# A change to a kernel

A Trainium2 kernel in raw Bass. Each change is traced through the code before it is run; then its result is given, and at the end why.

## The inputs

From the reference program:

~~~python
kernel_name = 'mk_seq_postln_d1_jaxref_r8_e687d2'
_drawn_inputs = setup_inputs
def setup_inputs(seed: int=0):
    np.random.seed(seed)
    _w = jnp.asarray
    def _L0_attn_setup():
        import jax, jax.numpy as jnp
        import numpy as np
        DIM = 128
        HEADS = 16
        HEAD_DIM = DIM // HEADS
        FEAT = 32
        B, N = (4, 512)
        def _elu1(x):
            return jnp.where(x > 0, x + 1.0, jnp.exp(x))
        key = jax.random.key(seed)
        k_x, k_qkv, k_proj, k_wo, k_bo = jax.random.split(key, 5)
        x = jax.random.normal(k_x, (B, N, DIM), dtype=jnp.float32)
        w_qkv = jax.random.normal(k_qkv, (DIM, 3 * DIM), dtype=jnp.float32) * (1.0 / np.sqrt(DIM))
        proj_matrix = jax.random.normal(k_proj, (HEADS, HEAD_DIM, FEAT), dtype=jnp.float32) * (1.0 / np.sqrt(HEAD_DIM))
        w_out = jax.random.normal(k_wo, (DIM, DIM), dtype=jnp.float32) * (1.0 / np.sqrt(DIM))
        b_out = jax.random.normal(k_bo, (DIM,), dtype=jnp.float32) * 0.01
        return {'x': x, 'w_qkv': w_qkv, 'proj_matrix': proj_matrix, 'w_out': w_out, 'b_out': b_out}
    _L0_attn_in = _L0_attn_setup()
    def _L0_ffn_setup():
        import jax, jax.numpy as jnp
        import numpy as np
        B, S, H, F, E = (4, 256, 128, 512, 8)
        key = jax.random.key(seed)
        ks = jax.random.split(key, 8)
        s = 1.0 / np.sqrt(H)
        sf = 1.0 / np.sqrt(F)
        return {'x': jax.random.normal(ks[0], (B, S, H), jnp.float32), 'wr': jax.random.uniform(ks[1], (H, E), jnp.float32, -s, s), 'br': jax.random.uniform(ks[2], (E,), jnp.float32, -s, s), 'w1': jax.random.uniform(ks[3], (E, H, F), jnp.float32, -s, s), 'b1': jax.random.uniform(ks[4], (E, F), jnp.float32, -s, s), 'w2': jax.random.uniform(ks[5], (E, F, H), jnp.float32, -sf, sf), 'b2': jax.random.uniform(ks[6], (E, H), jnp.float32, -sf, sf)}
    _L0_ffn_in = _L0_ffn_setup()
    _d = {'L0_attn_x': _L0_attn_in['x'], 'L0_attn_w_qkv': _L0_attn_in['w_qkv'], 'L0_attn_proj_matrix': _L0_attn_in['proj_matrix'], 'L0_attn_w_out': _L0_attn_in['w_out'], 'L0_attn_b_out': _L0_attn_in['b_out'], 'L0_ffn_wr': _L0_ffn_in['wr'], 'L0_ffn_br': _L0_ffn_in['br'], 'L0_ffn_w1': _L0_ffn_in['w1'], 'L0_ffn_b1': _L0_ffn_in['b1'], 'L0_ffn_w2': _L0_ffn_in['w2'], 'L0_ffn_b2': _L0_ffn_in['b2']}
    _x0 = _d['L0_attn_x']
    _d['L0_attn_x'] = jax.random.normal(jax.random.fold_in(jax.random.key(seed), 1), (4, 1024, 128), dtype=_x0.dtype)
    del _x0
    return _d
def setup_inputs(seed=0):
    import zlib
    import numpy as np
    out = dict(_drawn_inputs(seed))
    spreads = {}
    factors = {'L0_ffn_b1': 3.144}
    for name, (base, spread) in spreads.items():
        noise = np.random.default_rng([zlib.crc32(name.encode()), seed]).standard_normal(out[name].shape)
        drawn = base * np.exp(spread * noise) if base else spread * noise
        out[name] = jnp.asarray(drawn.astype(out[name].dtype))
    for name, factor in factors.items():
        out[name] = (out[name] * factor).astype(out[name].dtype)
    return out
~~~

## The kernel

This version passes the check below. Parts that the changes do not touch are left out, as marked.

~~~python
from contextlib import ExitStack
import concourse.bass as bass
from concourse import mybir
F32 = mybir.dt.float32
F32R = mybir.dt.float32r
BF16 = mybir.dt.bfloat16
I32 = mybir.dt.int32
ALU = mybir.AluOpType
ACT = mybir.ActivationFunctionType
AX = mybir.AxisListType
ENG = mybir.EngineType
P = 128
LN_EPS = 1e-5
DEN_EPS = 1e-8
def build(nc, x, w_qkv, proj, w_out, b_out, wr, br, w1, b1, w2, b2, out):
    B, N, D = x.shape
    H, HD, F = proj.shape
    E, _, FF = w1.shape
    T = B * N // P
    TB = N // P
    GT = 4
    G = T // GT
    NF = H * F
    C = NF // P
    HC = H // C
    CD = HC * HD
    FC = FF // P
# ... lines 28 to 31 left out
    assert D == P and C * P == NF and GT * P == 512 and FF == 512 and E == 8
# ... lines 33 to 37 left out
    with ctx:
        def sb(name, shape, dt=F32):
            return ctx.enter_context(nc.sbuf_tensor(name, shape, dt))
        def sem(name):
            return ctx.enter_context(nc.semaphore(name))
        pair = [ctx.enter_context(nc.psum_tensor(f"pair{i}", [P, 1024], F32)) for i in range(3)]
        bank = [pair[i // 2][:, (i % 2) * 512:(i % 2 + 1) * 512] for i in range(6)]
        bank += [ctx.enter_context(nc.psum_tensor(f"bank{i}", [P, 512], F32)) for i in range(6, 8)]
        ident = sb("ident", [P, P])
        before = sb("before", [P, P], BF16)
        ones_bf = sb("ones_bf", [P, P], BF16)
        head_mask = sb("head_mask", [P, H])
        wqkv_sb = sb("wqkv_sb", [P, 3 * D])
        proj_sb = sb("proj_sb", [P, F])
        proj_diag = sb("proj_diag", [P, H, F])
        wT = sb("wT", [P, 2, P])
        wq_part = sb("wq_part", [P, 2, NF], F32R)
        wkv_part = sb("wkv_part", [P, 2, NF + D + E], F32R)
        mean_of = sb("mean_of", [P, P])
# ... lines 57 to 68 left out
        wr_sb = sb("wr_sb", [P, E])
        br_sb = sb("br_sb", [P, E])
        WB = 6
        w1_slot = sb("w1_slot", [P, WB, FF])
        WX = FF + D + FC
        w2_sb = sb("w2_sb", [P, E * WX])
        w2_parts = w2_sb[:, :].rearrange("p (e x) -> p e x", e=E)
        b1_rows = sb("b1_rows", [E * FC, P])
# ... lines 77 to 79 left out
        x_all = sb("x_all", [P, T, D])
        xT_all = sb("xT_all", [P, 2, T * P], F32R)
        KB = 4
        kfeat = sb("kfeat", [P, KB, NF])
        VB = 2 * GT
        ksum = sb("ksum", [P, 2, NF])
# ... lines 86 to 144 left out
        xs_more = x_all[:, :, :].rearrange("p t d -> p (t d)")[:, 0:(NT - XS) * RW].rearrange("p (t w) -> p t w", w=RW)
# ... lines 146 to 156 left out
        proj_in = sem("proj_in")
        wr_in = sem("wr_in")
# ... lines 159 to 162 left out
        b1_turned = sem("b1_turned")
        b1_ready = sem("b1_ready")
# ... lines 165 to 174 left out
        w_feat_pre = sem("w_feat_pre")
        w_high = sem("w_high")
        w_low = sem("w_low")
        wr_mean = sem("wr_mean")
# ... lines 179 to 187 left out
        x_turned = sem("x_turned")
        xT_high = sem("xT_high")
        xT_low = sem("xT_low")
# ... lines 191 to 255 left out
        def reach(eng, s, count):
            if not isinstance(count, int) or count > 0:
                eng.wait_ge(s, count)
# ... lines 259 to 267 left out
        def product(out, weights, moving, spans, start=True):
            for w, m in ((0, 0), (0, 1), (1, 0)):
                for to, of in spans:
                    last = nc.tensor.matmul(out[:, to], weights[:, w, :], moving[:, m, of], start=(start and w + m == 0), stop=(w == 1))
            return last
        HALF = NF // 2
        UT, UB = T // 2, TB // 2
        def pair_sums(u):
            return u - (u + 1) // UB if u > 0 else 0
        def summed(u):
            return u % UB < UB - 1
        kv_spans = [(slice(0, HALF), slice(0, HALF)), (slice(512, 512 + HALF + D + E), slice(HALF, NF + D + E))]
        keys = [pair[i][:, :].rearrange("p (a f) -> p a f", a=2)[:, :, 0:HALF] for i in range(3)]
        values = [pair[i][:, 512 + HALF:512 + HALF + D + E] for i in range(3)]
        kvT_part = [pair[i][:, HALF:512] for i in range(3)]
        kv_bank, xT_bank = bank[6], bank[7]
        def kvT_pair(b):
            return ((b + 1) * TB + 4) % 3 if b < B - 1 else 2
        kexp = qexp
        hT = qfeat[:, 0, 2:4, :]
        q_bank = [bank[7], bank[0], bank[1], bank[2]]
        num_bank, den_bank = bank[3], bank[6]
        o_tiles = pair[2][:, :].rearrange("p (a f) -> p a f", a=2)[:, :, 0:2 * (D + E)].rearrange("p a (i f) -> p a i f", i=2)
        def rank_slots(g):
            return bank[5 if g < G - 3 else 7][:, 384:384 + (GT + 1) * E]
        xs_bank, h_bank, y_bank = bank[0], [bank[1], bank[2]], [bank[3], bank[6], bank[4], bank[5]]
        GA, GB = 4, 6
        NA, NB = [-((E * (P - 1) - g * GT * P) // P) for g in (GA, GB)]
        assert NA < XS < NB < NT and (NT - XS) * RW <= T * D and (NB - XS) * RW <= 2 * GT * D
        BATCHES = [range(i, i + 4) for i in range(0, 20, 4)] + [range(i, i + 3) for i in range(20, 29, 3)] + [range(29, 31), range(31, 33), range(33, 36)]
        ALONE = BATCHES[-1][-1] + 1
        assert ALONE == NT - 3
        LAST_OF = {tiles[-1]: j for j, tiles in enumerate(BATCHES)}
        NORMALISED_IN = {8: 0, 10: 1, 13: 2, 16: 3, 20: 4, 23: 5, 26: 6, 29: 7, 31: 8, 33: 9}
        STORED_FIRST = (2, 3, 3, 3, 3, 3, 3, 2, 1, 2, 3)
        def row_slot(t):
            return xs[:, t, :] if t < XS else xs_more[:, t - XS, :]
        block = ctx.enter_context(nc.Block())
        @block.sync
        def _(sp):
# ... lines 308 to 315 stand in the diff
            sp.dma_start(b1_rows[:, :], b1.rearrange("e (c p) -> (e c) p", p=P)).then_inc(b1_in, 16)
            load_x(1)
            sp.dma_start(bout_sb[:, :], b_out.rearrange("(a d) -> a d", a=1).to_broadcast([P, D])).then_inc(const_in, 16)
            sp.dma_start(br_sb[:, :], br.rearrange("(a d) -> a d", a=1).to_broadcast([P, E])).then_inc(const_in, 16)
            for g in range(2, G):
                load_x(g)
            empty_rows = sorted_rows.rearrange("(p n c r) w -> n p c (r w)", n=NPF, c=PC, r=PR)
            def prefill(n):
                sp.dma_start(empty_rows[n], pad_rows[:, :, :].rearrange("p r w -> p (r w)").unsqueeze(1).to_broadcast([P, PC, PR * RW])
                             ).then_inc(prefilled, 16)
            sp.wait_ge(pads_ready, 1)
            for n in range(NPF):
                prefill(n)
            for c in range(FC):
                sp.dma_start(w2_parts[:, :, c * D:(c + 1) * D], w2[:, c * P:(c + 1) * P, :].rearrange("e p h -> p e h")
                             ).then_inc(ffn_in, 16)
            sp.dma_start(w2_parts[:, :, FF:FF + D], b2.unsqueeze(0).to_broadcast([P, E, D])).then_inc(ffn_in, 16)
            w1_pieces = w1.rearrange("e h (c d) -> (e h c) d", d=P)
            def load_rows(t):
                reach(sp, xs_turned, t - XS + 1)
                at = offset(sp, ENG.SP, row_tab, t, E * CAP - P)
                sp.dma_start(row_slot(t), sorted_rows[bass.ds(at, P), :]).then_inc(xs_loaded[t % XS], 16)
            def load_weights(t):
                reach(sp, hid_pre, t - WB + 1)
                at = offset(sp, ENG.SP, e_tab, t, (E - 1) * FF, TAB_E)
                sp.dma_start(w1_slot[:, t % WB, :], w1_pieces[bass.ds(at, FF), :].rearrange("(p c) d -> p (c d)", c=FC)
                             ).then_inc(w1_loaded[t % WB], 16)
            for t in range(4):
                load_weights(t)
            for i in range(XR):
                sp.wait_ge(scattered[i], 16 * GT * len(range(i, GA, XR)))
            for t in range(4):
                load_rows(t)
            for t in range(4, WB):
                load_weights(t)
            for t in range(4, NA):
                load_rows(t)
            for t in range(WB, NA + 2):
                load_weights(t)
            for i in range(XR):
                sp.wait_ge(scattered[i], 16 * GT * len(range(i, GB, XR)))
            sp.wait_ge(res_ready, 2)
# ... lines 358 to 363 left out
            for i in range(XR):
                sp.wait_ge(scattered[i], 16 * GT * G // XR)
            sp.wait_ge(res_ready, G)
# ... lines 367 to 370 left out
            sp.wait_ge(stored, 16 * NT)
        @block.gpsimd
        def _(pool):
# ... lines 374 to 376 left out
            g_.memset(ident[:, :], 1.0).then_inc(zeroed, 1)
            g_.memset(head_mask[:, :], 1.0).then_inc(zeroed, 1)
            g_.memset(mean_of[:, :], 1.0 / D)
# ... lines 380 to 384 left out
            g_.affine_select(out=ident[:, :], in_=ident[:, :], compare_op=ALU.is_equal, fill=0.0, base=0,
                             pattern=[[-1, P]], channel_multiplier=1).then_inc(ident_ready, 1)
            g_.affine_select(out=head_mask[:, :], in_=head_mask[:, :], compare_op=ALU.is_ge, fill=0.0, base=0,
                             pattern=[[-HD, H]], channel_multiplier=1).then_inc(zeroed, 1)
# ... lines 389 to 391 left out
            g_.affine_select(out=head_mask[:, :], in_=head_mask[:, :], compare_op=ALU.is_ge, fill=0.0, base=HD - 1,
                             pattern=[[HD, H]], channel_multiplier=-1).then_inc(mask_ready, 1)
# ... lines 394 to 418 left out
            def residual_base(g):
                tiles = slice(g * GT, (g + 1) * GT)
                pool.wait_ge(x_turned, (g + 1) * GT)
                g_.tensor_tensor(x_all[:, tiles, :], x_all[:, tiles, :],
                                 bout_sb[:, :].unsqueeze(1).to_broadcast([P, GT, D]), ALU.add).then_inc(xb_done, 1)
            def score_base(g):
                tiles = slice(g * GT, (g + 1) * GT)
# ... lines 426 to 428 left out
                g_.tensor_tensor(x_score[:, tiles, :], vals[:, at:at + GT, D:D + E],
                                 bout_score[:, :].unsqueeze(1).to_broadcast([P, GT, E]), ALU.add).then_inc(xw_ready, 1)
            def inverse_deviation(g):
                par = g % 2
                pool.wait_ge(ve_ready, g + 1)
                reach(pool, x1_ready, g - 1)
# ... lines 435 to 443 left out
            def scatter(g, tiles):
# ... lines 445 to 450 left out
                for i in tiles:
# ... lines 452 to 460 left out
            def inverse_deviations(j):
                at = slice(BATCHES[j][0], BATCHES[j][-1] + 1)
# ... lines 463 to 469 left out
            def pair_sum(u):
                n = pair_sums(u)
                pool.wait_ge(k_done, 2 * u + 2)
                reach(pool, ksum_added, n - 1)
                at = 2 * u % KB
                g_.tensor_tensor(ksum[:, n % 2, :], kfeat[:, at, :], kfeat[:, at + 1, :], ALU.add).then_inc(ksum_ready, 1)
            for u in range(UT):
                if summed(u):
                    pair_sum(u)
                if u % 2:
                    score_base(u // 2)
            pool.wait_ge(const_in, 16 * 2)
            for g in range(G):
                residual_base(g)
            for s in range(G):
                group_step(s)
            scatter(G - 4, range(GT))
            token_numbers(G - 2)
            inverse_deviation(G - 2)
            scatter(G - 3, range(0, 2))
            token_numbers(G - 1)
            inverse_deviation(G - 1)
            scatter(G - 3, range(2, GT))
            scatter(G - 2, range(GT))
            scatter(G - 1, range(GT))
            inverse_deviations(0)
            for j, tiles in enumerate(BATCHES):
                half = STORED_FIRST[j]
                for t in tiles[0:half]:
                    store(t)
                if j + 1 < len(BATCHES):
                    inverse_deviations(j + 1)
                for t in tiles[half:]:
                    store(t)
            for t in range(ALONE, NT):
                store(t)
        @block.tensor
        def _(pe):
            mm = nc.tensor.matmul
            def keep_awake(n):
                for _ in range(n):
                    mm(bank[5][:, :], ones_bf[:, :], share[:, :].to_broadcast([P, 512]), start=True, stop=True)
            pe.wait_ge(ones_ready, 1)
            keep_awake(4)
            pe.wait_ge(ident_ready, 1)
# ... lines 515 to 546 stand in the diff
                    heads = slice(k * CD, (k + 1) * CD)
                    last = mm(kv_bank[heads, a * P:(a + 1) * P], weights(heads), feats[:, k * P:(k + 1) * P],
                              start=start, stop=stop, skip_group_check=True)
                return last
            def add_kv(t):
# ... lines 552 to 557 stand in the diff
                    add_to(1, lambda heads: ones_kv[:, :], kfeat[:, t % KB, :], False, False)
                add_to(0, lambda heads: vals[:, t % VB, heads], kfeat[:, t % KB, :], t % TB == 0, t % TB == TB - 1).then_inc(kv_added, 1)
            def add_pair_sum(u):
                n = pair_sums(u)
                pe.wait_ge(ksum_ready, n + 1)
                add_to(1, lambda heads: ones_kv[:, :], ksum[:, n % 2, :], False, False).then_inc(ksum_added, 1)
            def turn_kv(b):
                pe.wait_ge(kvT_kept, b + 1)
                pe.wait_ge(k_done, min((b + 1) * TB + 2, T))
                for a in range(2):
# ... lines 568 to 578 stand in the diff
                mm(bank[4][:, P:P + E], woutT[:, :], wr_mid[:, :], start=True, stop=True)
                mm(bank[4][:, P + E:P + 2 * E], bout_col[:, :].to_broadcast([P, P]), wr_mid[:, :], start=True, stop=True).then_inc(wout_pre, 1)
            def q_chunk(g, k):
                n = g * C + k
                reach(pe, q_done, n - QB + 1)
                if n in (1, 2):
                    pe.wait_ge(k_done, T - 1)
                    pe.wait_ge(v_ready, T - 1)
                mm(q_bank[n % QB][:, :], ones_bf[:, :], share[:, :].to_broadcast([P, 512]), start=True, stop=False)
                product(q_bank[n % QB], wq_part[:, :, k * P:(k + 1) * P], xT_all[:, :, g * 512:(g + 1) * 512],
                        [(slice(0, 512), slice(0, 512))], start=False).then_inc(q_pre, 1)
            turn_group(0)
            other_weights()
            pe.wait_ge(pool_consts, 1)
            for u in range(UT + 3):
                if u == UT + 2:
                    q_chunk(0, 2)
                if u > UB and u % UB == 2:
                    turn_kv(u // UB - 1)
                if 0 <= u < UT:
                    keys_values(2 * u)
# ... lines 600 to 605 stand in the diff
                    if u == UT:
                        q_chunk(0, 0)
                    add_kv(2 * u - 2)
                    if (u - 1) % UB:
                        add_pair_sum(u - 2)
                    if u == UT:
                        q_chunk(0, 1)
                    add_kv(2 * u - 1)
            def attend(g):
                b = g * GT // TB
                pe.wait_ge(q_done, C * (g + 1))
                pe.wait_ge(kv_kept, B)
                reach(pe, attnT_ready, g)
                for a, done in ((1, den_pre), (0, attn_pre)):
                    for k in range(C):
                        heads = slice(k * CD, (k + 1) * CD)
                        at = (b * 2 + a) * D + k * CD
                        last = mm((den_bank, num_bank)[a == 0][heads, :], kv_diag[:, at:at + CD], qfeat[:, g % 2, k, :],
                                  start=True, stop=True, skip_group_check=True)
                    last.then_inc(done, 1)
            def stay_awake(n, out):
                for _ in range(n):
                    mm(out, ones_bf[:, :], share[:, :].to_broadcast([P, 512]), start=True, stop=True)
            def project(g):
                pe.wait_ge(attnT_ready, g + 1)
                reach(pe, res_ready, g)
                reach(pe, mid_ready, g)
                for i in range(GT):
                    last = mm(o_tiles[:, i // 2, i % 2, :], attnT[:, g % 2, i * P:(i + 1) * P], wout_sb[:, :],
                              start=True, stop=True)
                last.then_inc(out_pre, 1)
            def ranks(g):
                pe.wait_ge(onehot_ready, g + 1)
                reach(pe, next_ready, g)
                reach(pe, row_ready, g)
                if g < G - 3:
                    pe.wait_ge(mid_ready, g + 2)
                mm(rank_slots(g), before[:, :], onehot[:, :, :].rearrange("p i e -> p (i e)"), start=True, stop=False)
                for i in range(GT):
                    last = mm(rank_slots(g)[:, (i + 1) * E:(GT + 1) * E], ones_bf[:, :],
# ... lines 646 to 661 left out
            def weights_of(t):
                w_at[t] = offset(pe, ENG.PE, w_tab, t, (E - 1) * WX)
                if t == 0:
                    pe.wait_ge(ffn_in, 16 * (FC + 1))
            def turn(t):
                pe.wait_ge(xs_loaded[t % XS], 16 * (t // XS + 1))
                reach(pe, xsT_ready, t)
                nc.tensor.transpose(xs_bank[:, 0:P], row_slot(t)[:, 0:D], ident[:, :]).then_inc(xs_turned, 1)
            def up(t):
                pe.wait_ge(xsT_ready, t + 1)
                pe.wait_ge(w1_loaded[t % WB], 16 * (t // WB + 1))
                reach(pe, hT_ready, FC * (t - 1))
                for k in range(FC):
                    last = mm(h_bank[t % 2][:, k * P:(k + 1) * P], w1_slot[:, t % WB, k * P:(k + 1) * P], xsT[:, t % 2, :],
                              start=True, stop=True)
                last.then_inc(hid_pre, 1)
            def down(t):
# ... lines 679 to 683 left out
                reach(pe, yx_ready, t - 3)
                for k in range(FC):
                    pe.wait_ge(hT_ready, FC * t + k + 1)
                    last = mm(y_bank[t % 4][:, 0:D], hT[:, t % 2, k * P:(k + 1) * P],
                              w2_sb[:, bass.ds(w_at[t] + k * D, D)], start=(k == 0), stop=(k == FC - 1))
                last.then_inc(y_pre, 1)
            def tile_step(s):
                if s + 2 < NT:
                    turn(s + 2)
                    weights_of(s + 2)
                if s + 1 < NT:
                    up(s + 1)
                down(s)
            for s in range(G):
                group_step(s)
            pe.wait_ge(q_done, C * (G - 1) + 2)
            stay_awake(12, bank[0])
            project(G - 2)
            attend(G - 1)
            ranks(G - 3)
            stay_awake(3, bank[2])
            turn(0)
            weights_of(0)
            stay_awake(6, bank[2])
            up(0)
            turn(1)
            weights_of(1)
            stay_awake(6, bank[2])
            project(G - 1)
            up(1)
            turn(2)
            weights_of(2)
            down(0)
            ranks(G - 2)
            up(2)
            turn(3)
            weights_of(3)
            down(1)
            ranks(G - 1)
            up(3)
            turn(4)
            weights_of(4)
            down(2)
            for s in range(3, NT):
                tile_step(s)
# ... lines 729 to 743 stand in the diff
            def exp_keys(t):
                act.wait_ge(kv_pre, t + 1)
                reach(act, k_done, t - 2)
                e = kexp[:, t % 3, :].rearrange("p (a f) -> p a f", a=2)
                if t % 2:
                    a_.activation(e, keys[t % 3], ACT.Relu, bias=zero[:, :], scale=-1.0).then_inc(k_neg, 1)
                    act.wait_ge(k_neg, t // 2 + 1)
                    a_.activation(kexp[:, t % 3, :], kexp[:, t % 3, :], ACT.Exp, bias=zero[:, :], scale=-1.0).then_inc(k_exp, 1)
                else:
                    a_.activation(e, keys[t % 3], ACT.Exp).then_inc(k_exp, 1)
            def keep_values(t):
                if t >= VB:
                    act.wait_ge(kv_added, t - VB + 1)
                    act.wait_ge(xw_ready, (t - VB) // GT + 1)
                a_.copy(vals[:, t % VB, :], values[t % 3]).then_inc(v_ready, 1)
            def keep_kvT(b):
                act.wait_ge(kv_added, (b + 1) * TB)
                reach(act, kvT_turned, b)
                a_.copy(kvT[:, :], kv_bank[:, 0:2 * P]).then_inc(kvT_kept, 1)
            def exp_q(g, k):
                n = g * C + k
                act.wait_ge(q_pre, n + 1)
                reach(act, q_done, n - QB + 1)
# ... lines 767 to 775 stand in the diff
                if u == UT + 1:
                    exp_q(0, 0)
                    exp_q(0, 1)
                if u > UB and u % UB == 1:
                    keep_kvT(u // UB - 1)
                if 0 <= u < UT:
# ... lines 782 to 787 stand in the diff
                act.wait_ge(den_pre, g + 1)
                reach(act, rden_ready, g - 1)
                a_.activation(den_inv[:, g % 2, :], den_bank[:, :], ACT.Ln, bias=den_eps[:, :]).then_inc(log_ready, 1)
                act.wait_ge(log_ready, g + 1)
                a_.activation(den_inv[:, g % 2, :], den_inv[:, g % 2, :], ACT.Exp, bias=zero[:, :], scale=-1.0).then_inc(inv_ready, 1)
            def layer_norm(g):
                par = g % 2
                act.wait_ge(shift_ready, g + 1)
                act.wait_ge(number_ready, g + 1)
                for i in range(GT):
                    last = a_.activation(x1[:, g % XR, i, 0:D], res[:, par, i, :], ACT.Identity,
                                         bias=shift[:, par, i:i + 1], scale=rstd[:, par, i:i + 1])
                last.then_inc(x1_ready, 1)
            def group_step(s):
                if 0 < s < G:
                    exp_q(s, 0)
                    exp_q(s, 1)
                if s < G:
                    exp_q(s, 2)
                if 0 <= s - 3 < G:
                    layer_norm(s - 3)
                if 0 <= s - 1 < G:
                    inverse(s - 1)
                if s < G:
                    exp_q(s, 3)
            w_at = {}
            def keep_rows(t):
                act.wait_ge(xs_turned, t + 1)
                reach(act, hid_pre, t - 1)
                a_.copy(xsT[:, t % 2, :], xs_bank[:, 0:P]).then_inc(xsT_ready, 1)
                w_at[t] = offset(act, ENG.Activation, w_tab, t, (E - 1) * WX)
            def gelu(t):
                if t == 0:
                    act.wait_ge(b1_ready, 1)
                    act.wait_ge(attn_pre, G)
                reach(act, y_pre, t - 1)
                act.wait_ge(hid_pre, t + 1)
                for k in range(FC):
                    a_.activation(hT[:, t % 2, k * P:(k + 1) * P], h_bank[t % 2][:, k * P:(k + 1) * P], ACT.Gelu,
                                  bias=w2_sb[:, bass.ds(w_at[t] + (FF + D + k), 1)]).then_inc(hT_ready, 1)
            def tile_step(s):
                if s + 2 < NT:
                    keep_rows(s + 2)
                if s + 1 < NT:
                    gelu(s + 1)
            for s in range(G):
                group_step(s)
            layer_norm(G - 3)
            inverse(G - 1)
            keep_rows(0)
            a_.preload_act_table_set("gelu_and_others")
            gelu(0)
            keep_rows(1)
            layer_norm(G - 2)
            gelu(1)
            keep_rows(2)
            gelu(2)
            keep_rows(3)
            layer_norm(G - 1)
            gelu(3)
            keep_rows(4)
            for s in range(3, NT):
                tile_step(s)
            a_.preload_act_table_set("natural_log_exp_and_others")
            def inverse_deviation(n, tiles):
                at = slice(tiles[0] - ALONE, tiles[-1] + 1 - ALONE)
                act.wait_ge(mv3_ready, tiles[-1] + 1)
                a_.activation(log3[:, at], mv3[:, tiles[0]:tiles[-1] + 1, 1], ACT.Ln, bias=ln_eps[:, :]).then_inc(log3_ready, 1)
                act.wait_ge(log3_ready, n + 1)
                a_.activation(inv3[:, at], log3[:, at], ACT.Exp, bias=zero[:, :], scale=-0.5).then_inc(inv3_ready, 1)
            inverse_deviation(0, (NT - 3, NT - 2))
            inverse_deviation(1, (NT - 1,))
        @block.vector
        def _(dve):
            v = nc.vector
            dve.wait_ge(mask_ready, 1)
            dve.wait_ge(proj_in, 16)
            v.tensor_tensor(proj_diag[:, :, :], proj_sb[:, :].unsqueeze(1).to_broadcast([P, H, F]),
                            head_mask[:, :].unsqueeze(2).to_broadcast([P, H, F]), ALU.mult).then_inc(proj_ready, 1)
# ... lines 867 to 876 stand in the diff
            v.tensor_copy(wkv_part[:, 0, NF + D:NF + D + E], wr_mid[:, :]).then_inc(wr_high, 1)
# ... lines 878 to 886 stand in the diff
                e, f, k = [a.rearrange("p (a f) -> p a f", a=2) if a is not keys[t % 3] else a
                           for a in (kexp[:, t % 3, :], kfeat[:, t % KB, :], keys[t % 3])]
                dve.wait_ge(k_exp, t + 1)
                if t % 2 == 0:
                    v.tensor_scalar(kexp[:, t % 3, :], kexp[:, t % 3, :], 1.0, None, ALU.min).then_inc(k_min, 1)
                    dve.wait_ge(k_min, t // 2 + 1)
                if t > TB and t % TB == 4:
                    keep_kv(t // TB - 1)
                reach(dve, kv_added, t - KB + 1)
                if t >= KB and summed((t - KB) // 2):
                    dve.wait_ge(ksum_ready, pair_sums((t - KB) // 2) + 1)
                dve.wait_ge(v_ready, t + 1)
                if t % 2:
                    v.scalar_tensor_tensor(f, k, 0.0, e, ALU.max, ALU.add).then_inc(k_done, 1)
                else:
                    v.scalar_tensor_tensor(f, k, 1.0, e, ALU.add, ALU.max).then_inc(k_done, 1)
            def keep_kv(b):
# ... lines 904 to 914 stand in the diff
            dve.wait_ge(pool_consts, 1)
            dve.wait_ge(const_in, 16 * 2)
            for u in range(UT):
# ... lines 918 to 923 stand in the diff
                n = g * C + k
                dve.wait_ge(q_exp, n + 1)
                reach(dve, attn_pre, g - 1)
                v.scalar_tensor_tensor(qfeat[:, g % 2, k, :], q_bank[n % QB][:, :], 1.0, qexp[:, (n + 2) % QB, :],
                                       ALU.max, ALU.min).then_inc(q_done, 1)
            q_features(0, 0)
            q_features(0, 1)
            keep_kv(B - 1)
            def newton_first(g):
                dve.wait_ge(inv_ready, g + 1)
                v.scalar_tensor_tensor(newton[:, :], den_bank[:, :], DEN_EPS, den_inv[:, g % 2, :],
                                       ALU.add, ALU.mult).then_inc(newton_ready, 1)
            def newton_second(g):
                dve.wait_ge(newton_ready, g + 1)
                v.scalar_tensor_tensor(newton[:, :], newton[:, :], 2.0, den_inv[:, g % 2, :],
                                       ALU.subtract, ALU.mult).then_inc(rden_ready, 1)
            def normalise(g):
                dve.wait_ge(rden_ready, g + 1)
                dve.wait_ge(attn_pre, g + 1)
                reach(dve, out_pre, g - 1)
                v.scalar_tensor_tensor(attnT[:, g % 2, :], num_bank[:, :], -1.0, newton[:, :],
                                       ALU.mult, ALU.mult).then_inc(attnT_ready, 1)
            def add_x(g):
                dve.wait_ge(out_pre, g + 1)
                dve.wait_ge(xb_done, g + 1)
                reach(dve, x1_ready, g - 1)
                v.tensor_tensor(res[:, g % 2, :, :].rearrange("p (a i) d -> p a i d", a=2), o_tiles[:, :, :, 0:D],
                                x_all[:, g * GT:(g + 1) * GT, :].rearrange("p (a i) d -> p a i d", a=2), ALU.add).then_inc(res_ready, 1)
            def add_x_score(g):
                dve.wait_ge(xw_ready, g + 1)
                v.tensor_tensor(mid_score[:, g % 2, :, :].rearrange("p (a i) d -> p a i d", a=2), o_tiles[:, :, :, D:D + E],
                                x_score[:, g * GT:(g + 1) * GT, :].rearrange("p (a i) d -> p a i d", a=2),
                                ALU.add).then_inc(mid_ready, 1)
            def statistics(g, i):
                dve.wait_ge(res_ready, g + 1)
                v.bn_stats(stats[:, i, :], res[:, g % 2, i, :]).then_inc(stats_ready, 1)
            def moments(g, i):
                dve.wait_ge(stats_ready, GT * g + i + 1)
                v.bn_aggr(mean_var[:, g % 2, i, :], stats[:, i, :]).then_inc(mv_ready, 1)
            def add_epsilon(g):
                dve.wait_ge(mv_ready, GT * (g + 1))
                v.tensor_scalar(var_eps[:, g % 2, :], mean_var[:, g % 2, :, 1], LN_EPS, None, ALU.add).then_inc(ve_ready, 1)
            def shift_of(g):
                par = g % 2
                dve.wait_ge(rstd_ready, g + 1)
                reach(dve, x1_ready, g - 1)
# ... lines 970 to 993 left out
            def choose(g):
                dve.wait_ge(tops_counted, g + 1)
                reach(dve, rank_pre, g)
# ... lines 997 to 1000 left out
            def row_numbers(g):
                dve.wait_ge(rank_pre, g + 1)
                reach(dve, next_ready, g)
# ... lines 1004 to 1069 left out
            def used_rows(start):
                tab().tensor_tensor(used_i[:, :], next_row[0:1, :], start[0:1, :], ALU.subtract).then_inc(tab_step, 1)
# ... lines 1072 to 1075 left out
            def ends_passed(ends, tiles, n):
                tab().tensor_tensor(past[:, tiles, :], tile_no[:, tiles].unsqueeze(2).to_broadcast([1, n, E - 1]),
                                    ends[:, 1:E].unsqueeze(1).to_broadcast([1, n, E - 1]), ALU.is_ge).then_inc(tab_step, 1)
            def experts_of(tiles):
                tab().tensor_reduce(t_expert[:, tiles], past[:, tiles, :], AX.X, ALU.add).then_inc(tab_step, 1)
            def jumps_of(tiles, n):
                tab().tensor_tensor(past_jump[:, tiles, :], past[:, tiles, :],
                                    jump[:, :].unsqueeze(1).to_broadcast([1, n, E - 1]), ALU.mult).then_inc(tab_step, 1)
            def sum_jumps(tiles):
                tab().tensor_reduce(t_jump[:, tiles], past_jump[:, tiles, :], AX.X, ALU.add).then_inc(tab_step, 1)
            def first_weights_of(tiles):
                tab().tensor_scalar(e_tab[:, tiles], t_expert[:, tiles], float(FF), None, ALU.mult).then_inc(tab_step, 1)
            def offsets_of(tiles):
                tab().tensor_scalar(w_tab[:, tiles], t_expert[:, tiles], float(WX), None, ALU.mult).then_inc(tab_step, 1)
# ... lines 1090 to 1094 left out
            def add_bias(t):
                row = row_slot(t)[:, 0:D]
                dve.wait_ge(yx_ready, t + 1)
                v.tensor_tensor(row, row, w2_sb[:, bass.ds(w_at[t] + FF, D)], ALU.add).then_inc(res3_ready, 1)
# ... lines 1099 to 1104 left out
            def add_row_epsilon(t):
                tiles = BATCHES[LAST_OF[t]]
                at = slice(tiles[0], t + 1)
                dve.wait_ge(mv3_ready, t + 1)
                v.tensor_scalar(ve3[:, at], mv3[:, at, 1], LN_EPS, None, ALU.add).then_inc(ve3_ready, 1)
            def normalise_tile(t, j):
                row = row_slot(t)[:, 0:D]
                dve.wait_ge(rstd3_ready, j + 1)
                v.tensor_scalar(row, row, mv3[:, t, 0:1], rstd3[:, t:t + 1], ALU.subtract, ALU.mult).then_inc(y_ready, 1)
# ... lines 1114 to 1117 left out
            def weights_of(t):
                if t == 0:
                    dve.wait_ge(ffn_in, 16 * (FC + 1))
                if t < NT:
                    w_at[t] = offset(dve, ENG.DVE, w_tab, t, (E - 1) * WX)
# ... lines 1123 to 1134 left out
            first, second, rest = slice(0, NA), slice(NA, NB), slice(NB, NT)
# ... lines 1136 to 1159 left out
            tab().tensor_tensor(first_tiles[:, :], tiles_end[:, 1:E + 1], tiles_end[:, 0:E], ALU.subtract).then_inc(tab_step, 1)
# ... lines 1161 to 1214 left out
            tab().tensor_tensor(left[:, :], tiles_f[:, :], first_tiles[:, :], ALU.subtract).then_inc(tab_step, 1)
# ... lines 1216 to 1234 left out
            tab().tensor_tensor(second_tiles[:, :], second_end[:, 1:E + 1], second_end[:, 0:E], ALU.subtract).then_inc(tab_step, 1)
# ... lines 1236 to 1240 left out
            tab().tensor_tensor(kept[:, :], both_tiles[:, 0:E - 1], first_tiles[:, 1:E], ALU.subtract).then_inc(tab_step, 1)
# ... lines 1242 to 1268 left out
            tab().tensor_tensor(left[:, :], tiles_f[:, :], both_tiles[:, :], ALU.subtract).then_inc(tab_step, 1)
# ... lines 1270 to 1272 left out
            tab().tensor_tensor(kept[:, :], tiles_f[:, 0:E - 1], both_tiles[:, 1:E], ALU.subtract).then_inc(tab_step, 1)
# ... lines 1274 to 1303 left out
            def root_first(n, tiles):
                dve.wait_ge(inv3_ready, n + 1)
                at = slice(tiles[0] - ALONE, tiles[-1] + 1 - ALONE)
                v.scalar_tensor_tensor(var_inv[:, at], mv3[:, tiles[0]:tiles[-1] + 1, 1], LN_EPS, inv3[:, at],
                                       ALU.add, ALU.mult).then_inc(root_step, 1)
            def root_second(n, tiles):
                dve.wait_ge(root_step, 3 * n + 1)
                at = slice(tiles[0] - ALONE, tiles[-1] + 1 - ALONE)
                v.scalar_tensor_tensor(half_less[:, at], var_inv[:, at], -0.5, inv3[:, at], ALU.mult, ALU.mult).then_inc(root_step, 1)
            def root_third(n, tiles):
                dve.wait_ge(root_step, 3 * n + 2)
                at = slice(tiles[0] - ALONE, tiles[-1] + 1 - ALONE)
                v.scalar_tensor_tensor(rstd3[:, tiles[0]:tiles[-1] + 1], half_less[:, at], 1.5, inv3[:, at],
                                       ALU.add, ALU.mult).then_inc(root_step, 1)
            def normalise_alone(t, n):
                row = row_slot(t)[:, 0:D]
                dve.wait_ge(root_step, 3 * n + 3)
                v.tensor_scalar(row, row, mv3[:, t, 0:1], rstd3[:, t:t + 1], ALU.subtract, ALU.mult).then_inc(y_ready, 1)
# ... lines 1322 to 1369 left out
~~~

## The check

Each version is built for the chip and then run in the instruction-level simulator with its race detector on. The run must end, and the outputs must be finite and agree with the reference within bounds. A version can fail by a data race, a semaphore race, a deadlock, NaN or inf, wrong values, a read of memory that it has not written, or a refusal by the build. The simulator fills memory that was never written with NaN and refuses most reads of bytes that still belong to an earlier tile.

## Change 1, to the kernel above

~~~diff
--- before.py
+++ after.py
@@ -308,8 +308,6 @@
             def load_x(g):
                 sp.dma_start(x_all[:, g * GT:(g + 1) * GT, :], x_groups[g]).then_inc(x_loaded[g], 16)
             sp.dma_start(wqkv_sb[:, :], w_qkv).then_inc(w_in, 16)
-            sp.dma_start(proj_sb[:, :], proj.rearrange("h d f -> (h d) f")).then_inc(proj_in, 16)
-            sp.dma_start(wr_sb[:, :], wr).then_inc(wr_in, 16)
             load_x(0)
             sp.dma_start(wout_sb[:, 0:D], w_out).then_inc(wout_in, 16)
             sp.dma_start(bout_col[:, :], b_out.rearrange("(d a) -> d a", a=1)).then_inc(wout_in, 16)
@@ -515,32 +513,33 @@
             pe.wait_ge(w_in, 16)
             for i in range(2):
                 nc.tensor.transpose(bank[0][:, i * P:(i + 1) * P], wqkv_sb[:, i * D:(i + 1) * D], ident[:, :]).then_inc(w_turned, 1)
-            keep_awake(1)
+            pe.wait_ge(wr_in, 16)
+            mm(bank[3][:, 0:E], mean_of[:, :], wr_sb[:, :], start=True, stop=True).then_inc(wr_mean, 1)
             pe.wait_ge(w_turn_kept, 1)
             pe.wait_ge(proj_ready, 1)
-            def feature_weights(i, out):
-                mm(out, wT[:, i, :], proj_diag[:, :, :].rearrange("p h f -> p (h f)"), start=True, stop=True).then_inc(w_feat_pre, 1)
-            feature_weights(1, bank[2][:, :])
-            pe.wait_ge(wr_in, 16)
-            mm(bank[3][:, 0:E], mean_of[:, :], wr_sb[:, :], start=True, stop=True).then_inc(wr_mean, 1)
+            def feature_weights(i, out, heads):
+                mm(out, wT[:, i, :], proj_diag[:, heads, :].rearrange("p h f -> p (h f)"), start=True, stop=True).then_inc(w_feat_pre, 1)
+            feature_weights(1, bank[1][:, 0:HALF], slice(0, H // 2))
+            feature_weights(1, bank[2][:, 0:HALF], slice(H // 2, H))
             def turn_group(g):
                 pe.wait_ge(x_loaded[g], 16)
-                reach(pe, xT_low, g)
+                reach(pe, xT_low, g + 1 if g else 0)
                 for i in range(GT):
                     nc.tensor.transpose(xT_bank[:, i * P:(i + 1) * P], x_all[:, g * GT + i, :], ident[:, :]).then_inc(x_turned, 1)
             def keys_values(t):
                 if t == 0:
-                    pe.wait_ge(w_high, 2)
-                    pe.wait_ge(w_low, 2)
+                    pe.wait_ge(w_high, 3)
+                    pe.wait_ge(w_low, 3)
                     pe.wait_ge(wr_high, 1)
                     pe.wait_ge(wr_low, 1)
-                pe.wait_ge(xT_high, t // GT + 1)
-                pe.wait_ge(xT_low, t // GT + 1)
+                parts = 1 if t < GT // 2 else t // GT + 2
+                pe.wait_ge(xT_high, parts)
+                pe.wait_ge(xT_low, parts)
                 reach(pe, k_done, t - 2)
                 reach(pe, v_ready, t - 2)
                 if t == 2:
                     pe.wait_ge(wout_ready, 2)
-                    pe.wait_ge(w_low, 3)
+                    pe.wait_ge(b1_ready, 1)
                 product(pair[t % 3], xT_all[:, :, t * P:(t + 1) * P], wkv_part, kv_spans).then_inc(kv_pre, 1)
             def add_to(a, weights, feats, start, stop):
                 for k in range(C):
@@ -552,6 +551,9 @@
                 b = t // TB
                 pe.wait_ge(k_done, t + 1)
                 pe.wait_ge(v_ready, t + 1)
+                if t == 0:
+                    pe.wait_ge(w_high, 4)
+                    pe.wait_ge(w_low, 4)
                 if t % TB == 0:
                     reach(pe, kvT_kept, b)
                 if not summed(t // 2):
@@ -568,11 +570,10 @@
                     last = nc.tensor.transpose(kvT_part[kvT_pair(b)][:, a * P:(a + 1) * P], kvT[:, a * P:(a + 1) * P], ident[:, :])
                 last.then_inc(kvT_turned, 1)
             def other_weights():
-                feature_weights(0, bank[5][:, :])
                 pe.wait_ge(wout_in, 16 * 2)
                 nc.tensor.transpose(bank[4][:, 0:P], wout_sb[:, 0:D], ident[:, :]).then_inc(wout_turned, 1)
                 pe.wait_ge(b1_in, 16)
-                nc.tensor.transpose(bank[6][:, 0:E * FC], b1_rows[:, :], ident[0:E * FC, 0:E * FC]).then_inc(b1_turned, 1)
+                nc.tensor.transpose(bank[4][:, 2 * P:2 * P + E * FC], b1_rows[:, :], ident[0:E * FC, 0:E * FC]).then_inc(b1_turned, 1)
             def score_weights():
                 pe.wait_ge(woutT_ready, 1)
                 pe.wait_ge(wr_mid_ready, 1)
@@ -600,6 +601,8 @@
                     if u == 0:
                         score_weights()
                     keys_values(2 * u + 1)
+                    if u == 0:
+                        feature_weights(0, kv_bank[:, :], slice(0, H))
                 if u % 2 == 0 and u // 2 + 1 < G:
                     turn_group(u // 2 + 1)
                 if 0 <= u - 1 < UT:
@@ -729,15 +732,22 @@
         @block.scalar
         def _(act):
             a_ = nc.scalar
+            act.dma_start(proj_sb[:, :], proj.rearrange("h d f -> (h d) f")).then_inc(proj_in, 16)
+            act.dma_start(wr_sb[:, :], wr).then_inc(wr_in, 16)
             a_.preload_act_table_set("natural_log_exp_and_others")
             act.wait_ge(w_turned, 2)
             a_.copy(wT[:, :, :].rearrange("p a b -> p (a b)"), bank[0][:, 0:2 * P]).then_inc(w_turn_kept, 1)
             act.wait_ge(ident_ready, 1)
             a_.copy(wkv_part[:, 0, NF:NF + D], wqkv_sb[:, 2 * D:3 * D]).then_inc(w_high, 1)
-            def high_weights(part, of):
-                a_.copy(part[:, 0, 0:NF], of).then_inc(w_high, 1)
-            act.wait_ge(w_feat_pre, 1)
-            high_weights(wkv_part, bank[2][:, :])
+            def high_weights(n, part, cols, of):
+                act.wait_ge(w_feat_pre, n)
+                a_.copy(part[:, 0, cols], of).then_inc(w_high, 1)
+            high_weights(1, wkv_part, slice(0, HALF), bank[1][:, 0:HALF])
+            high_weights(2, wkv_part, slice(HALF, NF), bank[2][:, 0:HALF])
+            def keep_xT_half(i):
+                tiles = slice(i * 2 * P, (i + 1) * 2 * P)
+                act.wait_ge(x_turned, (i + 1) * GT // 2)
+                a_.copy(xT_all[:, 0, tiles], xT_bank[:, tiles]).then_inc(xT_high, 1)
             def keep_xT(g):
                 act.wait_ge(x_turned, (g + 1) * GT)
                 a_.copy(xT_all[:, 0, g * 512:(g + 1) * 512], xT_bank[:, :]).then_inc(xT_high, 1)
@@ -767,9 +777,8 @@
                 if n in (0, 2, 3):
                     act.wait_ge(k_done, (T - 2, 0, T - 1, T)[n])
                 a_.activation(qexp[:, (n + 2) % QB, :], q_bank[n % QB][:, :], ACT.Exp, bias=minus_one[:, :]).then_inc(q_exp, 1)
-            keep_xT(0)
-            act.wait_ge(w_feat_pre, 2)
-            high_weights(wq_part, bank[5][:, :])
+            keep_xT_half(0)
+            keep_xT_half(1)
             act.wait_ge(wout_turned, 1)
             a_.copy(woutT[:, :], bank[4][:, 0:P]).then_inc(woutT_ready, 1)
             for u in range(UT + 2):
@@ -782,6 +791,8 @@
                     for t in (2 * u, 2 * u + 1):
                         exp_keys(t)
                         keep_values(t)
+                    if u == 0:
+                        high_weights(3, wq_part, slice(0, NF), kv_bank[:, :])
                 if u % 2 == 0 and u // 2 + 1 < G:
                     keep_xT(u // 2 + 1)
             def inverse(g):
@@ -867,10 +878,9 @@
             dve.wait_ge(w_high, 1)
             v.tensor_tensor(wkv_part[:, 1, NF:NF + D], wqkv_sb[:, 2 * D:3 * D], wkv_part[:, 0, NF:NF + D].bitcast(F32),
                             ALU.subtract).then_inc(w_low, 1)
-            def low_weights(part, of):
-                v.tensor_tensor(part[:, 1, 0:NF], of, part[:, 0, 0:NF].bitcast(F32), ALU.subtract).then_inc(w_low, 1)
-            dve.wait_ge(w_high, 2)
-            low_weights(wkv_part, bank[2][:, :])
+            def low_weights(n, part, cols, of):
+                dve.wait_ge(w_high, n)
+                v.tensor_tensor(part[:, 1, cols], of, part[:, 0, cols].bitcast(F32), ALU.subtract).then_inc(w_low, 1)
             dve.wait_ge(wr_mean, 1)
             v.tensor_tensor(wr_mid[:, :], wr_sb[:, :], bank[3][:, 0:E], ALU.subtract).then_inc(wr_mid_ready, 1)
             dve.wait_ge(wr_mid_ready, 1)
@@ -878,9 +888,15 @@
             dve.wait_ge(wr_high, 1)
             v.tensor_tensor(wkv_part[:, 1, NF + D:NF + D + E], wr_mid[:, :], wkv_part[:, 0, NF + D:NF + D + E].bitcast(F32),
                             ALU.subtract).then_inc(wr_low, 1)
+            low_weights(2, wkv_part, slice(0, HALF), bank[1][:, 0:HALF])
+            low_weights(3, wkv_part, slice(HALF, NF), bank[2][:, 0:HALF])
+            def low_part_half(i):
+                tiles = slice(i * 2 * P, (i + 1) * 2 * P)
+                dve.wait_ge(xT_high, i + 1)
+                v.tensor_tensor(xT_all[:, 1, tiles], xT_bank[:, tiles], xT_all[:, 0, tiles].bitcast(F32), ALU.subtract).then_inc(xT_low, 1)
             def low_part(g):
                 cols = slice(g * 512, (g + 1) * 512)
-                dve.wait_ge(xT_high, g + 1)
+                dve.wait_ge(xT_high, g + 2)
                 v.tensor_tensor(xT_all[:, 1, cols], xT_bank[:, :], xT_all[:, 0, cols].bitcast(F32),
                                 ALU.subtract).then_inc(xT_low, 1)
             def features(t):
@@ -904,11 +920,10 @@
                 dve.wait_ge(kvT_turned, b + 1)
                 v.tensor_tensor(kv_diag[:, b * 2 * D:(b + 1) * 2 * D], kvT_part[kvT_pair(b)], block_mask[:, :],
                                 ALU.mult).then_inc(kv_kept, 1)
-            low_part(0)
-            dve.wait_ge(w_high, 3)
-            low_weights(wq_part, bank[5][:, :])
+            low_part_half(0)
+            low_part_half(1)
             dve.wait_ge(b1_turned, 1)
-            v.tensor_copy(w2_parts[:, :, FF + D:WX], bank[6][:, 0:E * FC].rearrange("p (e c) -> p e c", e=E)).then_inc(b1_ready, 1)
+            v.tensor_copy(w2_parts[:, :, FF + D:WX], bank[4][:, 2 * P:2 * P + E * FC].rearrange("p (e c) -> p e c", e=E)).then_inc(b1_ready, 1)
             dve.wait_ge(wout_pre, 1)
             v.tensor_copy(wout_sb[:, D:D + E], bank[4][:, P:P + E]).then_inc(wout_ready, 1)
             v.tensor_copy(bout_score[:, :], bank[4][:, P + E:P + 2 * E]).then_inc(wout_ready, 1)
@@ -918,6 +933,8 @@
                 if u >= 0:
                     features(2 * u)
                     features(2 * u + 1)
+                if u == 0:
+                    low_weights(4, wq_part, slice(0, NF), kv_bank[:, :])
                 if u % 2 == 0 and u // 2 + 1 < G:
                     low_part(u // 2 + 1)
             def q_features(g, k):
~~~

### Trace

1. Hunks, in order.
- sync: the `proj_sb` and `wr_sb` loads leave the SP queue.
- tensor setup: one `keep_awake(1)` is removed. The `wr_mean` matmul (`bank[3]`) moves ahead of `w_turn_kept` and `proj_ready`. Key features are split into `bank[1][:, 0:256]` and `bank[2][:, 0:256]`.
- `turn_group` and `keys_values`: `xT_high`, `xT_low`, `w_high` and `w_low` are renumbered. `t == 2` waits on `b1_ready`.
- `add_kv(0)`: waits for `w_high` and `w_low` at 4.
- `other_weights`: the query features leave. The b1 transpose moves from `bank[6]` to `bank[4][:, 256:288]`.
- tensor loop: `feature_weights(0, kv_bank)` at u = 0.
- scalar: two DMAs, split `high_weights`, `keep_xT_half`, and `high_weights(3)` from `kv_bank`.
- vector: split `low_weights`, `low_part_half`, b1 read from `bank[4]`, and `low_weights(4)`.

2. Sizes: B = 4, N = 1024, so T = 32, TB = 8, G = 8, UT = 16, UB = 4; H = 16, F = 32, NF = 512, HALF = 256, E*FC = 32. Banks 0/1, 2/3 and 4/5 form `pair[0]`, `pair[1]` and `pair[2]`; 6 is `kv_bank` and 7 is `xT_bank`.

3. Moved loads. `proj_in` still gets 16 from one DMA, and DVE waits for it before reading `proj_sb`. `wr_in` likewise gets 16, and PE waits for it. DVE reads `wr_sb` only after `wr_mean`, which follows PE's `wr_in` wait. Scalar may issue DMAs. Both tiles have their writer before their first reader.

4. Does the earlier `wr_mean` matmul read `mean_of` too soon? It formerly sat behind `proj_ready`, hence `mask_ready`. Now `ident_ready` stands in front of it. The `mean_of` memset precedes the ident `affine_select` that increments it in the Pool stream. The Trainium skill's GPSIMD reference says a core starts instruction N+1 when its share of N is finished, and completion needs all eight cores. The later completion therefore covers the memset.

5. Weight counts. `w_high`: V copy 1, first key half 2, second 3, query weights 4, all on scalar. `w_low` follows on vector with 1, 2, 3, 4. `w_feat_pre` gives 1, 2, 3. `keys_values(0)` waits for 3 of both, which covers the reads of `bank[1]` and `bank[2]` before `pair[0]` and `pair[1]` are overwritten. `wr_high`, before it, covers the `bank[3]` read through `wr_mid`. Each half has 8 * 32 = 256 columns on both sides, so shapes agree.

6. Query weights in `kv_bank`. PE writes after `keys_values(1)`; scalar reads after `w_feat_pre` 3; vector after `w_high` 4; `add_kv(0)` waits for both at 4. Scalar reaches `high_weights(3)` after tiles 0 and 1, and vector reaches `low_weights(4)` after features 0 and 1; neither needs `add_kv(0)`, since `kv_added` is wanted only from `t >= KB`. No cycle. `wq_part` is complete before the first `q_chunk` at u = UT.

7. xT counts. Group 0 now gives 1 and 2, and group g gives g + 2. `parts` is 1 for t = 0, 1; 2 for t = 2, 3; 3 for t = 4; 9 for t = 31. `turn_group(1)` waits for `xT_low` 2, `turn_group(7)` for 8, meaning group 6 is finished. `low_part(7)` waits for `xT_high` 9, which `keep_xT(7)` supplies. The counts are sound.

8. Is group 0's early half ordered in `xT_bank`? PE runs four transposes into `bank[7]`, each with `.then_inc(x_turned, 1)`. Formerly scalar waited for 4. Now `act.wait_ge(x_turned, (i + 1) * GT // 2)` is 2 for i = 0, and the copy reads columns 0:256. PE then has transposes 3 and 4 to write at columns 256:512, with no wait between them and the second. The bytes are disjoint, but all four tiles lie in one 2 KiB bank over all 128 partitions. The Trainium skill's PSUM page says a TensorE write beside a ScalarE read in one bank and quadrant raises a collision even at disjoint columns, and that hardware does not arbitrate. Nothing in the stream stops transposes 3 and 4 from running during the copy.

9. The next pair on that bank. `low_part_half(0)` starts at `xT_high` 1 and reads `xT_bank[:, 0:256]`. Scalar goes on to `keep_xT_half(1)`, which needs only `x_turned` 4 and reads columns 256:512. No semaphore separates the two reads. The same page lists ScalarE read with VectorE read as a collision too.

10. Does the surrounding code treat a bank as the unit? `features` waits for `v_ready` before reading `keys`, although it does not read `vals`; the `values` copy shares the odd bank of the pair. `ranks` waits for `mid_ready` at g + 2 although slots at 384 and above do not overlap the `o_tiles` columns in bank 5. Those waits match bank-level ordering.

11. Bank 4 with b1 added. PE transposes `wout_sb` into columns 0:128 and increments `wout_turned`, then, after `b1_in`, writes columns 256:288. Scalar's `woutT` copy needs `wout_turned` alone, so a scalar read and a PE write can share bank 4. Later DVE reads columns 256:288 after `b1_turned`, while `score_weights` writes columns 128:144 after `woutT_ready` and `wr_mid_ready`. Neither follows `b1_ready`, and `keys_values(0)` needs only `xT_low` 1, so that pair is unordered as well. The `b1_ready` wait at t == 2 comes too late for it.

12. Weighing. Counts, shapes and waits show no deadlock, no unwritten read and no wrong bytes by overlap. What remains is same-bank access by two engines with nothing between: `bank[7]` first (PE write against scalar read, then scalar against vector), then `bank[4]`. Steps 8 and 9 come from the normal flow of group 0; in step 8 the signal for half the bank is given while PE still has two writes queued. The forecast is a PSUM bank conflict reported as a data race, on `xT_bank` first unless the schedule makes bank 4 meet earlier. The remaining doubt is whether the detector judges by bytes alone.

Verdict before the run: it fails with a data race (chance of passing: 14 in 100).

### Result

The version failed with a data race.

~~~text
PsumBankConflict: PSUM bank conflict (core 0): Activation READ(bank7) and the earlier PE WRITE(bank7) both use PSUM bank 7, partitions 0-31, and nothing orders them: the earlier instruction is PE instruction #13 and engine Activation is only synchronized with PE instructions through #11.
Prior Instruction I-1183 :  PE Matmult out=[dt.float32@bank7_set+384:[[512, 128], [1, 128]]] in=[dt.float32@ident_set:[[128, 128], [1, 128]], dt.float32@x_all_set+384:[[4096, 128], [1, 128]]] start_tensor_calc=True stop_tensor_calc=True is_transpose=True tile_size=(128, 128) tile_position=(0, 0)  update:S[x_turned]++1
Current Instruction I-3987 : ACT TensorCopy wait:S[x_turned]>=2 out=[dt.float32r@xT_all_set:[[8192, 128], [1, 256]]] in=[dt.float32@bank7_set:[[512, 128], [1, 256]]]  update:S[xT_high]++1
~~~

## Trying a fix

Step 8 found this fault: PE instruction #13 is group 0's transpose at `bank7` column 384, while the Activation copy's `x_turned` wait for 2 reaches only #11. Each half needs its own bank, which also settles step 9. Step 11's `bank[4]` slip is mended too.

~~~diff
--- before.py
+++ after.py
@@ -282,4 +282,5 @@
         kvT_part = [pair[i][:, HALF:512] for i in range(3)]
         kv_bank, xT_bank = bank[6], bank[7]
+        xT_half = (bank[7], bank[5])
         def kvT_pair(b):
             return ((b + 1) * TB + 4) % 3 if b < B - 1 else 2
@@ -526,5 +527,6 @@
                 reach(pe, xT_low, g + 1 if g else 0)
                 for i in range(GT):
-                    nc.tensor.transpose(xT_bank[:, i * P:(i + 1) * P], x_all[:, g * GT + i, :], ident[:, :]).then_inc(x_turned, 1)
+                    to = xT_bank if g else xT_half[i * 2 // GT]
+                    nc.tensor.transpose(to[:, i * P:(i + 1) * P], x_all[:, g * GT + i, :], ident[:, :]).then_inc(x_turned, 1)
             def keys_values(t):
                 if t == 0:
@@ -540,5 +542,4 @@
                 if t == 2:
                     pe.wait_ge(wout_ready, 2)
-                    pe.wait_ge(b1_ready, 1)
                 product(pair[t % 3], xT_all[:, :, t * P:(t + 1) * P], wkv_part, kv_spans).then_inc(kv_pre, 1)
             def add_to(a, weights, feats, start, stop):
@@ -574,5 +575,5 @@
                 nc.tensor.transpose(bank[4][:, 0:P], wout_sb[:, 0:D], ident[:, :]).then_inc(wout_turned, 1)
                 pe.wait_ge(b1_in, 16)
-                nc.tensor.transpose(bank[4][:, 2 * P:2 * P + E * FC], b1_rows[:, :], ident[0:E * FC, 0:E * FC]).then_inc(b1_turned, 1)
+                nc.tensor.transpose(bank[6][:, 0:E * FC], b1_rows[:, :], ident[0:E * FC, 0:E * FC]).then_inc(b1_turned, 1)
             def score_weights():
                 pe.wait_ge(woutT_ready, 1)
@@ -603,4 +604,5 @@
                     keys_values(2 * u + 1)
                     if u == 0:
+                        pe.wait_ge(b1_ready, 1)
                         feature_weights(0, kv_bank[:, :], slice(0, H))
                 if u % 2 == 0 and u // 2 + 1 < G:
@@ -748,5 +750,5 @@
                 tiles = slice(i * 2 * P, (i + 1) * 2 * P)
                 act.wait_ge(x_turned, (i + 1) * GT // 2)
-                a_.copy(xT_all[:, 0, tiles], xT_bank[:, tiles]).then_inc(xT_high, 1)
+                a_.copy(xT_all[:, 0, tiles], xT_half[i][:, tiles]).then_inc(xT_high, 1)
             def keep_xT(g):
                 act.wait_ge(x_turned, (g + 1) * GT)
@@ -894,5 +896,5 @@
                 tiles = slice(i * 2 * P, (i + 1) * 2 * P)
                 dve.wait_ge(xT_high, i + 1)
-                v.tensor_tensor(xT_all[:, 1, tiles], xT_bank[:, tiles], xT_all[:, 0, tiles].bitcast(F32), ALU.subtract).then_inc(xT_low, 1)
+                v.tensor_tensor(xT_all[:, 1, tiles], xT_half[i][:, tiles], xT_all[:, 0, tiles].bitcast(F32), ALU.subtract).then_inc(xT_low, 1)
             def low_part(g):
                 cols = slice(g * 512, (g + 1) * 512)
@@ -924,5 +926,5 @@
             low_part_half(1)
             dve.wait_ge(b1_turned, 1)
-            v.tensor_copy(w2_parts[:, :, FF + D:WX], bank[4][:, 2 * P:2 * P + E * FC].rearrange("p (e c) -> p e c", e=E)).then_inc(b1_ready, 1)
+            v.tensor_copy(w2_parts[:, :, FF + D:WX], bank[6][:, 0:E * FC].rearrange("p (e c) -> p e c", e=E)).then_inc(b1_ready, 1)
             dve.wait_ge(wout_pre, 1)
             v.tensor_copy(wout_sb[:, D:D + E], bank[4][:, P:P + E]).then_inc(wout_ready, 1)
~~~

Scalar and vector now read one half's bank while PE or the other reader works in the other. Bank 5 is next written by `keys_values(2)`, which waits for both counts at 2. The b1 transpose returns to bank 6, and PE waits for `b1_ready` before the query features overwrite it; vector supplies that before its loop, so no cycle appears. All counts stay. The remaining risk is a later fault that the early stop hid, perhaps in left-out lines. Chance of passing: 88 in 100.

The patched version passed the check.

The run confirms that the split of group 0 over banks 7 and 5, with b1 in bank 6, passes; the patched version was not run on a chip. The patch cures the fault and keeps the half-group start. It gives up b1's place in `bank[4]`, and PE now waits for `b1_ready` at u = 0 instead of at `t == 2`. The b1 hunks were not run alone, so the run does not prove that they were needed.

## Why change 1 failed

Two engines may not touch one PSUM bank and quadrant at the same time, whichever columns they use; the check reports such a pair when nothing orders it. Before the change, `keep_xT(0)` waited for `(g + 1) * GT`, 4, so every transpose of group 0 was finished before the copy began.

A chip is exposed too: the Trainium skill's PSUM page says that a TensorE write beside a ScalarE read in one bank and quadrant raises `PSUM_COLLISION`, even at disjoint columns, and that the reads mostly return wrong data. No chip run is shown.

The trace in hindsight. Step 8 decided it, with the forecast of `xT_bank` first in step 12. Step 12's doubt whether the detector "judges by bytes alone" is settled: it judges by bank.

Step 9's pair on bank 7 was not reported; the patched version separates it by `bank[5]`. Step 9 leaves out the vector read in `low_part_half(0)` against transposes 3 and 4, which nothing ordered either; the same split removes that pair. Step 11's bank 4 pairs were not reported either, and they are gone with b1 in `bank[6]`; step 11 leaves out one more pair there, scalar's `woutT` copy against the vector read of b1. Step 7's counts recompute: `xT_low` reaches 9 for group 7, and t = 31 needs 9. Step 10 reads intent from neighbouring waits, which is inference.

To carry over. When a wait on a PSUM producer is lowered so that a reader starts after part of the writes, check whether the remaining writes, or an unordered read by another engine, fall in the same 2 KiB bank and quadrant; disjoint columns do not separate two engines.
